# Per-bank, per-pair split of the q/k/v, output-projection, residual and feed-forward work across the slots of the five-engine pipeline

A Trainium2 kernel in raw Bass, reviewed for correctness before it was run.

## The reference

~~~python
import numpy as np
import jax
import jax.numpy as jnp
def _softmax(x, axis=-1):
    return jax.nn.softmax(x, axis=axis)
def _gelu(x):
    return jax.nn.gelu(x, approximate=True)
def _silu(x):
    return jax.nn.silu(x)
def _sigmoid(x):
    return jax.nn.sigmoid(x)
def _layernorm(x, axis=-1, eps=1e-05):
    m = jnp.mean(x, axis=axis, keepdims=True)
    v = jnp.var(x, axis=axis, keepdims=True)
    return (x - m) / jnp.sqrt(v + eps)
def _scatter_add(tgt, idx, src, axis=0):
    return tgt.at[idx].add(src)
def _segment_sum(src, seg, n):
    return jax.ops.segment_sum(src, seg, n)
kernel_name = 'mk_xattn_ffn_d1_seqx_r8_17efa5'
def setup_inputs(seed: int=0):
    np.random.seed(seed)
    _w = jnp.asarray
    def _rec_inputs():
        import jax
        import jax.numpy as jnp
        _rk = jax.random.key(seed)
        x = 7.22e-05 + 1 * jax.random.normal(jax.random.fold_in(_rk, 1), (32, 64, 512), jnp.float32)
        _lenS = 64 - jax.random.randint(jax.random.fold_in(_rk, 7), (32,), 0, max(1, 64 // 4) + 1, jnp.int32)
        _lenS2 = 64 - jax.random.randint(jax.random.fold_in(_rk, 8), (32,), 0, max(1, 64 // 4) + 1, jnp.int32)
        _ctx_4096P = jax.random.normal(jax.random.fold_in(_rk, 11), (32, 16, 512), jnp.float32)
        _ctx_4096c = jax.random.dirichlet(jax.random.fold_in(_rk, 511), 0.3 * jnp.ones((16,), jnp.float32), (32, 64))
        _ctx_4096t = jnp.einsum('bsk,bkd->bsd', _ctx_4096c, _ctx_4096P)
        _ctx_4096t = _ctx_4096t * jax.lax.rsqrt(jnp.mean(jnp.square(_ctx_4096t)) + 1e-12) * 0.953939
        ctx_4096 = 4.13588e-05 + 0.999923 * (_ctx_4096t + 0.3 * jax.random.normal(jax.random.fold_in(_rk, 611), (32, 64, 512), jnp.float32))
        return (x, ctx_4096)
    x, ctx_4096 = _rec_inputs()
    def _L0_xattn_setup():
        import jax, jax.numpy as jnp
        import numpy as np
        HEADS = 8
        WINDOW = 16
        def _pointwise(W, b, t):
            return jnp.einsum('oc,bct->bot', W, t) + b[None, :, None]
        key = jax.random.key(seed)
        ks = jax.random.split(key, 10)
        B, C, T = (4, 64, 512)
        s = 0.02
        return {'x': jax.random.normal(ks[0], (B, C, T), jnp.float32), 'cond': jax.random.normal(ks[1], (B, C, T), jnp.float32), 'Wq': jax.random.normal(ks[2], (C, C), jnp.float32) * s, 'bq': jnp.zeros((C,), jnp.float32), 'Wk': jax.random.normal(ks[3], (C, C), jnp.float32) * s, 'bk': jnp.zeros((C,), jnp.float32), 'Wv': jax.random.normal(ks[4], (C, C), jnp.float32) * s, 'bv': jnp.zeros((C,), jnp.float32), 'Wo': jax.random.normal(ks[5], (C, C), jnp.float32) * s, 'bo': jnp.zeros((C,), jnp.float32)}
    _L0_xattn_all = _L0_xattn_setup()
    _L0_xattn_in = {k: v for k, v in _L0_xattn_all.items() if k in ('Wq', 'bq', 'Wk', 'bk', 'Wv', 'bv', 'Wo', 'bo')}
    del _L0_xattn_all
    def _L0_ffn_setup():
        import jax, jax.numpy as jnp
        import numpy as np
        BITS = 4
        GROUP_SIZE = 128
        IN_FEATURES = 512
        OUT_FEATURES = 512
        BATCH, SEQ = (4, 256)
        def dequantize(qweight, qzeros, scales, g_idx, bits=BITS):
            pack = 32 // bits
            maxq = (1 << bits) - 1
            K = qweight.shape[0] * pack
            N = qweight.shape[1]
            ki = jnp.arange(K, dtype=jnp.int32)
            w = qweight[ki // pack] >> (ki % pack * bits)[:, None] & maxq
            ni = jnp.arange(N, dtype=jnp.int32)
            z = qzeros[:, ni // pack] >> (ni % pack * bits)[None, :] & maxq
            return (w - z[g_idx]).astype(scales.dtype) * scales[g_idx]
        key = jax.random.key(seed)
        k1, k2, k3, k4, k5 = jax.random.split(key, 5)
        n_groups = IN_FEATURES // GROUP_SIZE
        pack = 32 // BITS
        x = jax.random.normal(k1, (BATCH, SEQ, IN_FEATURES), dtype=jnp.float16)
        qweight = jax.random.randint(k2, (IN_FEATURES // 32 * BITS, OUT_FEATURES), 0, 2147483647, dtype=jnp.int32)
        qzeros = jax.random.randint(k3, (n_groups, OUT_FEATURES // 32 * BITS), 0, 2147483647, dtype=jnp.int32)
        scales = (jax.random.uniform(k4, (n_groups, OUT_FEATURES), dtype=jnp.float32) * 0.01 + 0.001).astype(jnp.float16)
        g_idx = jnp.arange(IN_FEATURES, dtype=jnp.int32) // GROUP_SIZE
        bias = jax.random.normal(k5, (OUT_FEATURES,), dtype=jnp.float16)
        return {'x': x, 'qweight': qweight, 'qzeros': qzeros, 'scales': scales, 'g_idx': g_idx, 'bias': bias}
    _L0_ffn_all = _L0_ffn_setup()
    _L0_ffn_in = {k: v for k, v in _L0_ffn_all.items() if k in ('qweight', 'qzeros', 'scales', 'g_idx', 'bias')}
    del _L0_ffn_all
    return {'x': x, 'ctx_4096': ctx_4096, 'L0_xattn_Wq': _L0_xattn_in['Wq'], 'L0_xattn_bq': _L0_xattn_in['bq'], 'L0_xattn_Wk': _L0_xattn_in['Wk'], 'L0_xattn_bk': _L0_xattn_in['bk'], 'L0_xattn_Wv': _L0_xattn_in['Wv'], 'L0_xattn_bv': _L0_xattn_in['bv'], 'L0_xattn_Wo': _L0_xattn_in['Wo'], 'L0_xattn_bo': _L0_xattn_in['bo'], 'L0_ffn_qweight': _L0_ffn_in['qweight'], 'L0_ffn_qzeros': _L0_ffn_in['qzeros'], 'L0_ffn_scales': _L0_ffn_in['scales'], 'L0_ffn_g_idx': _L0_ffn_in['g_idx'], 'L0_ffn_bias': _L0_ffn_in['bias']}
def reference(x, ctx_4096, L0_xattn_Wq, L0_xattn_bq, L0_xattn_Wk, L0_xattn_bk, L0_xattn_Wv, L0_xattn_bv, L0_xattn_Wo, L0_xattn_bo, L0_ffn_qweight, L0_ffn_qzeros, L0_ffn_scales, L0_ffn_g_idx, L0_ffn_bias):
    import jax
    import jax.numpy as jnp
    def _L0_xattn_ref(x, cond, Wq, bq, Wk, bk, Wv, bv, Wo, bo):
        import jax, jax.numpy as jnp
        import numpy as np
        HEADS = 8
        WINDOW = 16
        def _pointwise(W, b, t):
            return jnp.einsum('oc,bct->bot', W, t) + b[None, :, None]
        B, C, T = x.shape
        H, W = (HEADS, WINDOW)
        hd = C // H
        scale = hd ** (-0.5)
        pad_left = W // 2
        pad_right = W - pad_left - 1
        q = _pointwise(Wq, bq, x)
        k = _pointwise(Wk, bk, cond)
        v = _pointwise(Wv, bv, cond)
        k = jnp.pad(k, ((0, 0), (0, 0), (pad_left, pad_right)))
        v = jnp.pad(v, ((0, 0), (0, 0), (pad_left, pad_right)))
        idx = jnp.arange(T)[:, None] + jnp.arange(W)[None, :]
        k_win = k[:, :, idx].reshape(B, H, hd, T, W)
        v_win = v[:, :, idx].reshape(B, H, hd, T, W)
        qh = q.reshape(B, H, hd, T)
        dots = jnp.einsum('bhdt,bhdtw->bhtw', qh, k_win) * scale
        attn = jax.nn.softmax(dots, axis=-1)
        out = jnp.einsum('bhtw,bhdtw->bhdt', attn, v_win)
        out = out.reshape(B, C, T)
        return _pointwise(Wo, bo, out)
    def _L0_ffn_ref(x, qweight, qzeros, scales, g_idx, bias):
        import jax, jax.numpy as jnp
        import numpy as np
        BITS = 4
        GROUP_SIZE = 128
        IN_FEATURES = 512
        OUT_FEATURES = 512
        BATCH, SEQ = (4, 256)
        def dequantize(qweight, qzeros, scales, g_idx, bits=BITS):
            pack = 32 // bits
            maxq = (1 << bits) - 1
            K = qweight.shape[0] * pack
            N = qweight.shape[1]
            ki = jnp.arange(K, dtype=jnp.int32)
            w = qweight[ki // pack] >> (ki % pack * bits)[:, None] & maxq
            ni = jnp.arange(N, dtype=jnp.int32)
            z = qzeros[:, ni // pack] >> (ni % pack * bits)[None, :] & maxq
            return (w - z[g_idx]).astype(scales.dtype) * scales[g_idx]
        W = dequantize(qweight, qzeros, scales, g_idx)
        x2d = x.reshape(-1, x.shape[-1])
        out = jnp.matmul(x2d, W, preferred_element_type=jnp.float32)
        out = out.astype(jnp.float16).reshape(x.shape[:-1] + (W.shape[1],))
        out = out + bias
        return out.astype(x.dtype)
    x = x + _L0_xattn_ref(_layernorm(x, axis=-1), ctx_4096, L0_xattn_Wq, L0_xattn_bq, L0_xattn_Wk, L0_xattn_bk, L0_xattn_Wv, L0_xattn_bv, L0_xattn_Wo, L0_xattn_bo)
    x = x + _L0_ffn_ref(_layernorm(x, axis=-1), L0_ffn_qweight, L0_ffn_qzeros, L0_ffn_scales, L0_ffn_g_idx, L0_ffn_bias)
    return x
_drawn_inputs = setup_inputs
def setup_inputs(seed=0):
    import zlib
    import numpy as np
    out = dict(_drawn_inputs(seed))
    spreads = {'L0_xattn_bq': (0.0, 0.8),
     'L0_xattn_bk': (0.0, 2.0),
     'L0_xattn_bv': (0.0, 0.8),
     'L0_xattn_bo': (0.0, 0.302)}
    factors = {'ctx_4096': 6.214,
     'L0_xattn_Wq': 8.0,
     'L0_xattn_Wk': 8.0,
     'L0_xattn_Wv': 5.99,
     'L0_xattn_Wo': 3.916}
    for name, (base, spread) in spreads.items():
        noise = np.random.default_rng([zlib.crc32(name.encode()), seed]).standard_normal(out[name].shape)
        drawn = base * np.exp(spread * noise) if base else spread * noise
        out[name] = jnp.asarray(drawn.astype(out[name].dtype))
    for name, factor in factors.items():
        out[name] = (out[name] * factor).astype(out[name].dtype)
    return out
~~~

## The kernel before

This version passed the check below.

Parts that the change does not touch are left out, as marked.

~~~python
from contextlib import ExitStack
import concourse.bass as bass
from concourse import mybir
F32 = mybir.dt.float32
BF16 = mybir.dt.bfloat16
F16 = mybir.dt.float16
I32 = mybir.dt.int32
ALU = mybir.AluOpType
ACT = mybir.ActivationFunctionType
AX = mybir.AxisListType
P = 128
B, C, T = 32, 64, 512
H, WIN = 8, 16
HD = C // H
HH = H // 2
PAIRS = 2
NB = 2 * PAIRS
STEPS = B // NB
QB = 16
KB = 32
NU = T // QB
LEFT = WIN // 2
TP = (NU - 1) * QB + KB
OCT = 8
NQ = NU // 4
SLOTS = 8
GROUPS, IN_F, OUT_F = 4, 512, 512
NIB = 8
KC = IN_F // P
EPS = 1e-5
MASKED = -1e30
SUM_LAG, NORM_LAG = 1, 2
TURN_LAG, REST_LAG, VALUE_LAG = 4, 5, 6
S_BANKS = 3
LEVELS = 5
LAST_ON_BANK = {0: 6, 1: 7, 2: 5}
class Step:
# ... lines 38 to 40 left out
    def after(self, per, event=0):
        return self.i * (2 * per) + (self.k * per + event + 1)
    def before(self, per):
        return self.i * (2 * per) + self.k * per
    def shift(self, d):
        return Step(self.i, self.k + d)
def run_steps(eng, step):
# ... lines 48 to 55 left out
    step(Step(0, STEPS + 1), True, False, False, False)
def lagged(s, lag, cur, done, at):
    if s >= lag:
        return [(at, s - lag)] if cur else []
    return [(at.shift(-1), s - lag + SLOTS)] if done else []
def build(nc, x, ctx_in, wq, bq, wk, bk, wv, bv, wo, bo, qweight, qzeros, scales, g_idx, bias, out):
# ... lines 62 to 64 left out
    with ExitStack() as es:
        def sb(name, shape, dt=F32):
            return es.enter_context(nc.sbuf_tensor(name, shape, dt))
        def ps(name):
            return es.enter_context(nc.psum_tensor(name, [P, 512], F32))
        def sem(name):
            return es.enter_context(nc.semaphore(name))
# ... lines 72 to 171 left out
        x1_var = sem("x1_var")
        x1_rstd = sem("x1_rstd")
        xn_ready = sem("xn_ready")
        q_done = sem("q_done")
        k_done = sem("k_done")
        v_done = sem("v_done")
        q_out = sem("q_out")
        k_out = sem("k_out")
        v_out = sem("v_out")
        q_rest = sem("q_rest")
        k_rest = sem("k_rest")
# ... lines 183 to 198 left out
        att_ready = sem("att_ready")
        wo_done = sem("wo_done")
        x1_ready = sem("x1_ready")
        x2_ready = sem("x2_ready")
        x2_main = sem("x2_main")
# ... lines 204 to 206 left out
        ff_done = sem("ff_done")
        ff_out = sem("ff_out")
        ffb_ready = sem("ffb_ready")
        out_ready = sem("out_ready")
        N_LOADS = 2 * (2 + 2 + 4) + 6 + 2 * NB + 1 + KC + 3
# ... lines 212 to 220 left out
        def of_head(q, h):
            rows = slice(h * NB * HD, (h + 1) * NB * HD)
            return (att[rows, q, :, :].rearrange("p f (u t) -> p (f u) t", t=QB),
                    ps_o[rows, :].rearrange("p (a h t) -> p a h t", h=HH, t=QB)[:, :, h, :])
        block = es.enter_context(nc.Block())
        @block.sync
        def _(sp):
            def load(at):
                if at.k > 0:
                    sp.wait_ge(xn_ready, at.before(2))
                sp.dma_start(x_sb[:, :, :], x_row(at, x_v)).then_inc(x_in, 16)
                if at.k > 0:
                    sp.wait_ge(k_done, at.before(2))
                    sp.wait_ge(v_done, at.before(2))
                sp.dma_start(c_sb[:, :, :], x_row(at, ctx_v)).then_inc(c_in, 16)
            def load_residual(at):
                sp.wait_ge(x1_ready, at.before(2))
                sp.dma_start(xr_sb[:, :, :], x_row(at, x_v)).then_inc(xr_in, 16)
            def store(at):
                for pr in range(PAIRS):
                    sp.wait_ge(out_ready, at.after(2, pr))
                    sp.dma_start(x_row(at, out_v)[:, pr, :], x1[:, pr, :]).then_inc(stored[pr], 16)
            load(Step(0, 0))
            sp.wait_ge(setup_zeroed, 4)
            for b in range(2):
                r = slice(b * C, (b + 1) * C)
                sp.dma_start(wq_in[r, r], wq).then_inc(setup_loaded, 16)
                sp.dma_start(wk_in[r, r], wk).then_inc(setup_loaded, 16)
                for half in range(2):
                    rows = slice(half * 64 + b * 32, half * 64 + b * 32 + 32)
                    sp.dma_start(wv_in[rows, r], wv[half * 32:half * 32 + 32, :]).then_inc(setup_loaded, 16)
                    for pr in range(PAIRS):
                        cols = wo_in[r, 2 * pr + half, :].rearrange("p (h b c) -> p h b c", h=HH, b=NB)
                        sp.dma_start(cols[:, :, 2 * pr + b, :],
                                     wo[:, half * 32:half * 32 + 32].rearrange("o (h c) -> o h c", c=HD)
                                     ).then_inc(setup_loaded, 16)
            for b in range(2):
                r = slice(b * C, (b + 1) * C)
                sp.dma_start(bq_sb[r, :], bq.unsqueeze(1)).then_inc(setup_loaded, 16)
                sp.dma_start(bk_sb[r, :], bk.unsqueeze(1)).then_inc(setup_loaded, 16)
                sp.dma_start(bo_sb[r, :], bo.unsqueeze(1)).then_inc(setup_loaded, 16)
            for b in range(NB):
                for half in range(2):
                    sp.dma_start(bv_sb[b * 32:b * 32 + 32, half:half + 1],
                                 bv[half * 32:half * 32 + 32].unsqueeze(1)).then_inc(setup_loaded, 16)
            sp.dma_start(bias_sb[:, :], bias.unsqueeze(0).broadcast_to([P, OUT_F])).then_inc(setup_loaded, 16)
            for c in range(KC):
# ... lines 268 to 288 left out
            for pr in range(PAIRS):
                sp.wait_ge(stored[pr], 16 * STEPS)
        @block.gpsimd
        def _(pool):
# ... lines 293 to 297 left out
            pool.iota(t_i[:, :], pattern=[[0, H], [1, QB]], base=0, channel_multiplier=0).then_inc(iotas, 1)
            pool.memset(minus_half[:, :], -0.5).then_inc(half_ready, 1)
            pool.memset(eps[:, :], EPS).then_inc(half_ready, 1)
            pool.wait_ge(half_ready, 2)
            def root(at, mv, var_done, rs, rs_done):
                pool.wait_ge(var_done, at.after(2, 1))
                pool.tensor_tensor(rs[:, :], mv[:, :, 1], eps[:, :], ALU.add).then_inc(rs_done, 1)
                pool.wait_ge(rs_done, at.after(2, 0))
                pool.tensor_tensor(rs[:, :], rs[:, :], minus_half[:, :], ALU.pow).then_inc(rs_done, 1)
            def rest_of_pair(at, pr):
                pool.wait_ge(q_out, at.after(2, pr))
                if pr == 0:
                    pool.wait_ge(q_diag_ready, at.before(2))
                pool.tensor_tensor(q_parts[:, 1, pr, :], q32[:, :], q_parts[:, 0, pr, :],
                                   ALU.subtract).then_inc(q_rest, 1)
                pool.wait_ge(k_out, at.after(2, pr))
                real = slice(LEFT, LEFT + T)
                pool.tensor_tensor(k_parts[at.par][:, 1, pr, real], k32[:, :],
                                   k_parts[at.par][:, 0, pr, real], ALU.subtract).then_inc(k_rest, 1)
            def rest_of_v(at, part):
                pool.wait_ge(v_main, at.after(2, part))
                pool.tensor_tensor(half_of_blocks(v_parts[:, 1, :], part), half_of_blocks(vt32[:, :], part),
                                   half_of_blocks(v_parts[:, 0, :], part), ALU.subtract).then_inc(v_rest, 1)
            def sum_rows(at, k):
                pool.wait_ge(exped, at.after(8, k))
                src, width, lo = bank_of_probs(k), KB // 2, 0
                for level in range(LEVELS):
                    a, b = src[..., 0:width], src[..., width:2 * width]
                    if level:
                        pool.wait_ge(summing, at.after(8 * LEVELS, LEVELS * k + level - 1))
                    if level == LEVELS - 1:
                        if at.k > 0 or k >= 2:
                            pool.wait_ge(inverted, at.before(8) + k - 1)
                        dst = row_sum[:, k % 2, :].unsqueeze(2)
                    else:
                        dst = tree[:, :, lo:lo + width]
                        src = dst
                    if level == 0:
                        dst = dst.rearrange("p (u q) w -> p u q w", q=PAIRS)
                    pool.tensor_tensor(dst, a, b, ALU.add).then_inc(summing, 1)
                    lo += width
                    width //= 2
            def normalise(at, k):
                pool.wait_ge(inverted, at.after(8, k))
                src = bank_of_probs(k)
                inv = inv_sum[:, k % 2, :].rearrange("p (u q) -> p u q", q=PAIRS)
                pool.tensor_tensor(src, src, inv.unsqueeze(3).broadcast_to([P, OCT, PAIRS, KB]),
                                   ALU.mult).then_inc(normed, 1)
            def step(at, done2, done, cur, nxt):
                for s in range(SLOTS):
                    if nxt and s == 1:
                        root(at.shift(1), mean_var, x_var, rstd, x_rstd)
                    if done and s == 7:
                        root(at.shift(-1), mean_var2, x1_var, rstd2, x1_rstd)
                    for st, k in lagged(s, SUM_LAG, cur, done, at):
                        sum_rows(st, k)
                    for st, k in lagged(s, NORM_LAG, cur, done, at):
                        normalise(st, k)
                    if cur and s in (0, 5):
                        rest_of_v(at, s // 5)
                    if nxt and s in (3, 4):
                        rest_of_pair(at.shift(1), s - 3)
            root(Step(0, 0), mean_var, x_var, rstd, x_rstd)
            rest_of_pair(Step(0, 0), 0)
            rest_of_pair(Step(0, 0), 1)
            run_steps(pool, step)
        @block.scalar
        def _(act):
            act.wait_ge(setup_loaded, 16 * N_LOADS)
            def q_and_k_out(at, pr):
                act.wait_ge(q_done, at.after(2, pr))
                if not (at.k == 0 and pr == 0):
                    act.wait_ge(q_rest, at.before(2) + pr)
                if at.k > 0 and pr == 0:
                    act.wait_ge(q_diag_ready, at.before(2))
                act.activation(q32[:, :], ps_m[0][:, :], ACT.Identity, bias=bq_sb[:, 0:1])
                act.activation(q_parts[:, 0, pr, :], ps_m[0][:, :], ACT.Identity,
                               bias=bq_sb[:, 0:1]).then_inc(q_out, 1)
                act.wait_ge(k_done, at.after(2, pr))
                if not (at.k == 0 and pr == 0):
                    act.wait_ge(k_rest, at.before(2) + pr)
                act.activation(k32[:, :], ps_m[1][:, :], ACT.Identity, bias=bk_sb[:, 0:1])
                act.activation(k_parts[at.par][:, 0, pr, LEFT:LEFT + T], ps_m[1][:, :], ACT.Identity,
                               bias=bk_sb[:, 0:1]).then_inc(k_out, 1)
            def v_half_out(at, half):
                act.wait_ge(v_done, at.after(2, half))
                act.wait_ge(vt_ready, at.before(2))
                act.activation(v32[:, half, LEFT:LEFT + T], ps_m[half][:, :], ACT.Identity,
                               bias=bv_sb[:, half:half + 1]).then_inc(v_out, 1)
            def main_of_v(at, part):
                if part == 0:
# ... lines 389 to 400 left out
            def main_of_probs(at, q):
                act.wait_ge(turned, at.after(8, q))
                if at.k > 0 or q >= 2:
                    act.wait_ge(valued, at.before(8) + q - 1)
                act.activation(pt[:, q % 2, 0, :, :],
                               ps_t[q % 2][:, :].rearrange("p (u c) -> p u c", c=P), ACT.Copy).then_inc(p_main, 1)
            def take_out(at, q):
                act.wait_ge(valued, at.after(8, q))
                if q == 0:
                    act.wait_ge(wo_done, at.before(2))
                for h in range(HH):
                    op = act.activation(*of_head(q, h), ACT.Copy)
                op.then_inc(att_ready, 1)
            def main_of_x2(at, pr):
                act.wait_ge(x2_ready, at.after(2, pr))
                if at.k > 0:
                    act.wait_ge(ft_done, at.shift(-1).after(2, pr))
                act.activation(x2_parts[:, pr, 0, :], x2[:, pr, :], ACT.Copy).then_inc(x2_main, 1)
            def x2_turned_out(at, pr):
                act.wait_ge(ft_done, at.after(2, pr))
                if at.k > 0:
                    act.wait_ge(ff_done, at.shift(-1).after(2, pr))
                act.activation(x2t[:, pr, :], ps_m[pr][:, :].bitcast(F16), ACT.Copy).then_inc(ft_out, 1)
            def ffn_out(at, pr):
                act.wait_ge(ff_done, at.after(2, pr))
                if at.k > 0:
                    act.wait_ge(ffb_ready, at.shift(-1).after(2, pr))
                act.activation(ff16[:, pr, :], ps_m[pr][:, :], ACT.Copy).then_inc(ff_out, 1)
            def step(at, done2, done, cur, nxt):
                for s in range(SLOTS):
                    if cur and s in (0, 2):
                        main_of_v(at, s // 2)
                    if done2 and s in (1, 2):
                        for pr in range(PAIRS):
                            (x2_turned_out if s == 1 else ffn_out)(at.shift(-2), pr)
                    if nxt and s in (3, 4):
                        q_and_k_out(at.shift(1), s - 3)
                    if nxt and s == 5:
                        v_half_out(at.shift(1), 0)
                        v_half_out(at.shift(1), 1)
                    if cur:
                        exp_bank(at, s)
                    for st, q in lagged(s, TURN_LAG, cur, done, at):
                        main_of_probs(st, q)
                    for st, q in lagged(s, VALUE_LAG, cur, done, at):
                        take_out(st, q)
                    if done and s == 7:
                        main_of_x2(at.shift(-1), 0)
                        main_of_x2(at.shift(-1), 1)
            q_and_k_out(Step(0, 0), 0)
            q_and_k_out(Step(0, 0), 1)
            v_half_out(Step(0, 0), 0)
            v_half_out(Step(0, 0), 1)
            run_steps(act, step)
        @block.vector
        def _(dve):
            done = [0]
            def in_order(instruction):
                done[0] += 1
                instruction.then_inc(consts, 1)
                dve.wait_ge(consts, done[0])
            for par in range(2):
                in_order(dve.memset(k_parts[par][:, :, :, :], 0.0))
# ... lines 464 to 483 left out
            in_order(dve.tensor_scalar(hi_f[:, :], t_f[:, 0:KB], float(WIN - 1), MASKED, ALU.is_gt, ALU.mult))
            in_order(dve.tensor_tensor(lo_f[:, :], lo_f[:, :], hi_f[:, :], ALU.add))
            in_order(dve.tensor_copy(window[:, :, :], lo_f[:, :].unsqueeze(1).broadcast_to([P, 16, KB])))
            dve.wait_ge(setup_loaded, 16 * N_LOADS)
# ... lines 488 to 495 left out
            in_order(dve.tensor_scalar(neg, g, 0.0, float(GROUPS), ALU.is_lt, ALU.mult))
            in_order(dve.tensor_tensor(g, g, neg, ALU.add))
            in_order(dve.tensor_scalar(g, g, 0.0, float(GROUPS - 1), ALU.max, ALU.min))
            in_order(dve.tensor_scalar(hot_h[0:GROUPS, :], g, part_f[0:GROUPS, 0:1], None, ALU.is_equal))
            hot_at = done[0]
            in_order(dve.tensor_tensor(nib_i[:, :], word_i[:, :],
                                       shift_i[:, 0:1].broadcast_to([P, KC * OUT_F]),
# ... lines 503 to 508 left out
                in_order(dve.tensor_tensor(lev_h[:, cols], nib_f[:, cols], ps_t[0][:, :], ALU.subtract))
                dve.wait_ge(setup_pe, 2 * c + 2)
                in_order(dve.tensor_tensor(w_ffn[:, c, :], lev_h[:, cols], ps_t[1][:, :], ALU.mult))
            dve.wait_ge(setup_pe, 2 * KC + 1)
            for n, tile in enumerate((wq_t, wk_t, wv_t)):
                dve.tensor_copy(tile[:, :], ps_m[0][:, n * P:(n + 1) * P]).then_inc(wt_copied, 1)
            dve.wait_ge(setup_pe, 2 * KC + 2)
            dve.tensor_copy(wo_t[:, :, :], ps_m[1][:, :].rearrange("p (n c) -> p n c", c=P)).then_inc(wt_copied, 1)
            assert hot_at == HOT_AT, hot_at
            def moments(at, src, st, stats_done, mv, var_done):
                for pr in range(PAIRS):
                    dve.bn_stats(st[:, pr, :], src[:, pr, :]).then_inc(stats_done, 1)
                dve.wait_ge(stats_done, at.after(2, 1))
                dve.memset(gate[:, :], 0.0)
                for pr in range(PAIRS):
                    dve.bn_aggr(mv[:, pr, :], st[:, pr, :]).then_inc(var_done, 1)
            def normed_rows(at, src, dst, mv, rs, ready):
                for pr in range(PAIRS):
                    dve.tensor_scalar(dst[:, pr, :], src[:, pr, :], mv[:, pr, 0:1], rs[:, pr:pr + 1],
                                      ALU.subtract, ALU.mult).then_inc(ready, 1)
            def moments_x(at):
                dve.wait_ge(x_in, at.before(16) + 16)
                moments(at, x_sb, stats, x_stats, mean_var, x_var)
            def norm_x(at):
                dve.wait_ge(x_rstd, at.after(2, 1))
                dve.wait_ge(q_done, at.before(2))
                normed_rows(at, x_sb, xn, mean_var, rstd, xn_ready)
            def q_diagonals(at, pr):
                dve.wait_ge(q_rest, at.after(2, pr))
                if at.k >= 2 and pr == 0:
                    dve.wait_ge(scored, at.shift(-1).before(8))
                src = q_parts[:, :, pr, :].rearrange("p a (u t) -> p a u t", t=QB)
                dst = q_diag[at.par][:, :, :, :].rearrange("p (a q u) h t -> p a q u h t", a=2, q=PAIRS)
                for h in range(H):
                    op = dve.tensor_scalar(dst[:, :, pr, :, h, :], src, head_of_row[:, h:h + 1], None, ALU.mult)
                op.then_inc(q_diag_ready, 1)
            def turn_v(at, half):
                dve.wait_ge(v_out, at.after(2, half))
                if half == 0:
                    dve.wait_ge(v_rest, at.before(2))
                keys = v32[:, half, :]
                src = bass.AP(keys.tensor, keys.offset, [keys.ap[0], [QB, NU], [1, KB]])
                dst = vt32[:, half * NU * KB:(half + 1) * NU * KB].rearrange("p (u c) -> p u c", c=KB)
                dve.transpose(dst, src).then_inc(vt_ready, 1)
            def v_diagonals(at, part, batches):
                if batches[0] == 0:
                    dve.wait_ge(v_rest, at.after(2, part))
                    dve.wait_ge(valued, at.before(8) - (4 if part == 0 and at.k else 0))
                blocks = slice(part * NU // 2, (part + 1) * NU // 2)
                src = v_parts[:, :, :].rearrange("p a (f u h c) -> p (a f) u h c", f=2, h=HH, c=HD)[:, :, blocks]
                for b in batches:
                    op = dve.tensor_scalar(v_diag[:, :, blocks, :, b, :], src, batch_of_row[:, b:b + 1], None, ALU.mult)
                if batches[-1] == NB - 1:
                    op.then_inc(v_diag_ready, 1)
# ... lines 563 to 567 left out
            def invert(at, k):
                dve.wait_ge(summing, at.after(8 * LEVELS, LEVELS * k + LEVELS - 1))
                if at.k > 0 or k >= 2:
                    dve.wait_ge(normed, at.before(8) + k - 1)
                dve.reciprocal(inv_sum[:, k % 2, :], row_sum[:, k % 2, :]).then_inc(inverted, 1)
            def rest_of_probs(at, q):
                dve.wait_ge(p_main, at.after(8, q))
                dve.tensor_tensor(pt[:, q % 2, 1, :, :], ps_t[q % 2][:, :].rearrange("p (u c) -> p u c", c=P),
                                  pt[:, q % 2, 0, :, :], ALU.subtract).then_inc(p_rest, 1)
            def residual(at):
                dve.wait_ge(xr_in, at.before(16) + 16)
                for pr in range(PAIRS):
                    dve.wait_ge(wo_done, at.after(2, pr))
                    dve.wait_ge(stored[pr], at.before(16))
                    dve.scalar_tensor_tensor(x1[:, pr, :], ps_m[pr][:, :], bo_sb[:, 0:1], xr_sb[:, pr, :],
                                             ALU.add, ALU.add).then_inc(x1_ready, 1)
            def moments_x1(at):
                dve.wait_ge(x1_ready, at.after(2, 1))
                moments(at, x1, stats2, x1_stats, mean_var2, x1_var)
            def norm_x1(at):
                dve.wait_ge(x1_rstd, at.after(2, 1))
                normed_rows(at, x1, x2, mean_var2, rstd2, x2_ready)
            def rest_of_x2(at, pr):
                dve.wait_ge(x2_main, at.after(2, pr))
                dve.wait_ge(x2_ready, at.after(2, pr))
                dve.tensor_tensor(x2_parts[:, pr, 1, :], x2[:, pr, :], x2_parts[:, pr, 0, :],
                                  ALU.subtract).then_inc(x2_rest, 1)
            def outputs(at, pr):
                dve.wait_ge(ff_out, at.after(2, pr))
                dve.wait_ge(out_ready, at.before(2) + pr)
                dve.tensor_tensor(ffb[:, :], ff16[:, pr, :], bias_sb[:, :], ALU.add).then_inc(ffb_ready, 1)
                dve.wait_ge(ffb_ready, at.after(2, pr))
                dve.tensor_tensor(x1[:, pr, :], x1[:, pr, :], ffb[:, :], ALU.add).then_inc(out_ready, 1)
            def step(at, done2, done, cur, nxt):
                for s in range(SLOTS):
                    if cur:
                        maxima(at, s)
                    for st, q in lagged(s, REST_LAG, cur, done, at):
                        rest_of_probs(st, q)
                    for st, k in lagged(s, SUM_LAG, cur, done, at):
                        invert(st, k)
                    if nxt and s == 0:
                        moments_x(at.shift(1))
                    if done2 and s == 0:
                        rest_of_x2(at.shift(-2), 0)
                        rest_of_x2(at.shift(-2), 1)
                    if nxt and s == 1:
                        norm_x(at.shift(1))
                    if done and s in (0, 1):
                        v_diagonals(at.shift(-1), 1, (range(0, 1), range(1, NB))[s])
                    if cur and s in (2, 3):
                        v_diagonals(at, 0, (range(0, 2), range(2, NB))[s - 2])
                    if done2 and s in (2, 3):
                        outputs(at.shift(-2), s - 2)
                    if nxt and s in (4, 5):
                        q_diagonals(at.shift(1), s - 4)
                    if done and s == 6:
                        residual(at.shift(-1))
                        moments_x1(at.shift(-1))
                    if done and s == 7:
                        norm_x1(at.shift(-1))
                    if nxt and s == 7:
                        turn_v(at.shift(1), 0)
                        turn_v(at.shift(1), 1)
            first = Step(0, 0)
            moments_x(first)
            norm_x(first)
            q_diagonals(first, 0)
            q_diagonals(first, 1)
            turn_v(first, 0)
            turn_v(first, 1)
            run_steps(dve, step)
        @block.tensor
        def _(pe):
            pe.wait_ge(consts, HOT_AT)
            for c in range(KC):
                hot = hot_h[0:GROUPS, c * P:(c + 1) * P]
                if c:
                    pe.wait_ge(consts, HOT_AT + 3 + 2 * (c - 1) + 1)
                pe.matmul(ps_t[0][:, :], hot, z_h[0:GROUPS, :], start=True, stop=True).then_inc(setup_pe, 1)
                if c:
                    pe.wait_ge(consts, HOT_AT + 3 + 2 * (c - 1) + 2)
                pe.matmul(ps_t[1][:, :], hot, s_h[0:GROUPS, :], start=True, stop=True).then_inc(setup_pe, 1)
            pe.wait_ge(setup_loaded, 16 * N_LOADS)
            for n, tile in enumerate((wq_in, wk_in, wv_in)):
                last = pe.transpose(ps_m[0][:, n * P:(n + 1) * P], tile[:, :], ident[:, :])
            last.then_inc(setup_pe, 1)
            for n in range(4):
                last = pe.transpose(ps_m[1][:, n * P:(n + 1) * P], wo_in[:, n, :], ident[:, :])
            last.then_inc(setup_pe, 1)
            pe.wait_ge(wt_copied, 4)
            def project_q_k(at, pr):
                pe.wait_ge(xn_ready, at.after(2, pr))
                if pr == 0 and at.k > 0:
                    pe.wait_ge(v_out, at.before(2))
                    if at.k > 2:
                        pe.wait_ge(ff_out, at.shift(-2).before(2))
                if pr == 1:
                    pe.wait_ge(q_out, at.after(2, 0))
                pe.matmul(ps_m[0][:, :], wq_t[:, :], xn[:, pr, :], start=True, stop=True).then_inc(q_done, 1)
                if pr == 0:
                    pe.wait_ge(c_in, at.before(16) + 16)
                if pr == 1:
                    pe.wait_ge(k_out, at.after(2, 0))
                pe.matmul(ps_m[1][:, :], wk_t[:, :], c_sb[:, pr, :],
                          start=True, stop=True).then_inc(k_done, 1)
            def project_v(at, half):
                pe.wait_ge(k_out if half else q_out, at.after(2, 1))
                for pr in range(PAIRS):
                    last = pe.matmul(ps_m[half][pr * 64:pr * 64 + 64, :], wv_t[:, half * 64:half * 64 + 64],
                                     c_sb[:, pr, :], start=True, stop=True)
                last.then_inc(v_done, 1)
            def scores(at, k):
                octet, side = k // 2, k % 2
                bank = ps_s[k % S_BANKS]
# ... lines 683 to 690 left out
                pe.matmul(bank[:, :], row_pick[rows, :],
                          window[rows, :, :].rearrange("p c w -> p (c w)"),
                          start=True, stop=False, skip_group_check=True)
                for u in range(OCT):
                    for pr in range(PAIRS):
                        blk = octet * OCT + u
                        cell = (u * PAIRS + pr) * KB
                        for qp, kp in ((0, 0), (0, 1), (1, 0)):
                            last = pe.matmul(bank[:, cell:cell + KB],
                                             q_diag[at.par][rows, (qp * PAIRS + pr) * NU + blk, :, :]
                                             .rearrange("p h t -> p (h t)"),
                                             k_parts[at.par][rows, kp, pr, blk * QB:blk * QB + KB],
                                             start=False, stop=False, skip_group_check=True)
                last.then_inc(scored, 1)
            def shift_scores(at, k):
                pe.wait_ge(maxed, at.after(8, k))
                pe.matmul(ps_s[k % S_BANKS][:, :].rearrange("p (c w) -> p c w", w=KB), minus_ident[:, :],
                          row_max[:, k % S_BANKS, :].unsqueeze(2).broadcast_to([P, 16, KB]),
                          start=False, stop=True, skip_group_check=True).then_inc(shifted, 1)
            def turn_probs(at, q):
                pe.wait_ge(normed, at.after(8, 2 * (q // 2) + 1))
                if at.k > 0 or q >= 2:
                    pe.wait_ge(p_rest, at.before(8) + q - 1)
                for j in range(4):
                    last = pe.transpose(ps_t[q % 2][:, j * P:(j + 1) * P],
                                        probs[:, q // 2, 4 * (q % 2) + j, :, :].rearrange("p b w -> p (b w)"),
                                        ident[:, :])
                last.then_inc(turned, 1)
            def values(at, q):
                if q in (0, NQ // 2):
                    pe.wait_ge(v_diag_ready, at.after(2, q // (NQ // 2)))
                pe.wait_ge(p_rest, at.after(8, q))
                if at.k > 0 or q > 0:
                    pe.wait_ge(att_ready, at.before(8) + q)
                for half in range(2):
                    for j in range(4):
                        cell = (half * 4 + j) * 64
                        terms = ((0, 0), (0, 1), (1, 0))
                        for n, (vp, pp) in enumerate(terms):
                            last = pe.matmul(ps_o[:, cell:cell + 64],
                                             v_diag[:, vp * 2 + half, 4 * q + j, :, :, :]
                                             .rearrange("p h b c -> p (h b c)"),
                                             pt[:, q % 2, pp, j, half * 64:half * 64 + 64],
                                             start=n == 0, stop=n == len(terms) - 1)
                last.then_inc(valued, 1)
            def project_out(at, nxt):
                pe.wait_ge(att_ready, at.after(8, NQ - 1))
                if nxt:
                    pe.wait_ge(v_out, at.shift(2).after(2, 1))
                else:
                    pe.wait_ge(ff_out, at.before(2))
                for pr in range(PAIRS):
                    for half in range(2):
                        last = pe.matmul(ps_m[pr][:, :], wo_t[:, 2 * pr + half, :],
                                         att[:, :, half, :], start=half == 0, stop=half == 1)
                    last.then_inc(wo_done, 1)
            def turn_x2(at, pr):
                pe.wait_ge(x2_rest, at.after(2, pr))
                for part in range(2):
                    for c in range(KC):
                        n = part * KC + c
                        last = pe.transpose(ps_m[pr][:, :].bitcast(F16)[:, n * P:(n + 1) * P],
                                            x2_parts[:, pr, part, c * P:(c + 1) * P], ident16[:, :])
                last.then_inc(ft_done, 1)
            def feed_forward(at, pr):
                pe.wait_ge(ft_out, at.after(2, pr))
                for n in range(2 * KC):
                    last = pe.matmul(ps_m[pr][:, :], x2t[:, pr, n * P:(n + 1) * P], w_ffn[:, n % KC, :],
                                     start=n == 0, stop=n == 2 * KC - 1)
                last.then_inc(ff_done, 1)
            def step(at, done2, done, cur, nxt):
                for s in range(SLOTS):
                    for st, q in lagged(s, VALUE_LAG, cur, done, at):
                        values(st, q)
                    if cur:
                        shift_scores(at, s)
                    for st, q in lagged(s, TURN_LAG, cur, done, at):
                        turn_probs(st, q)
                    if cur and s < SLOTS - 1:
                        scores(at, s + 1)
                    if nxt and s == SLOTS - 1:
                        scores(at.shift(1), 0)
                    if done2 and s in (0, 1):
                        for pr in range(PAIRS):
                            (turn_x2 if s == 0 else feed_forward)(at.shift(-2), pr)
                    if nxt and s in (2, 3):
                        project_q_k(at.shift(1), s - 2)
                    if nxt and s == 4:
                        project_v(at.shift(1), 0)
                        project_v(at.shift(1), 1)
                    if done and s == 5:
                        project_out(at.shift(-1), nxt)
            first = Step(0, 0)
            project_q_k(first, 0)
            project_q_k(first, 1)
            project_v(first, 0)
            project_v(first, 1)
            scores(first, 0)
            run_steps(pe, step)
HOT_AT = 3 + 19 + 1 + NIB + 1 + 5
_INS = ['x', 'ctx_4096', 'L0_xattn_Wq', 'L0_xattn_bq', 'L0_xattn_Wk', 'L0_xattn_bk', 'L0_xattn_Wv', 'L0_xattn_bv',
        'L0_xattn_Wo', 'L0_xattn_bo', 'L0_ffn_qweight', 'L0_ffn_qzeros', 'L0_ffn_scales', 'L0_ffn_g_idx',
        'L0_ffn_bias']
def kernel(**inputs):
# ... lines 795 to 800 left out
    for name in _INS:
        a = _np.ascontiguousarray(inputs[name])
        arrays[f"in_{name}"] = a
        args.append(nc.dram_tensor(f"in_{name}", a.shape, _mybir.dt.from_np(a.dtype), kind="ExternalInput").ap())
    result = nc.dram_tensor("result", (B, C, T), F32, kind="ExternalOutput").ap()
# ... lines 806 to 809 left out
~~~

## The change

The change spreads work that used to sit in one slot over neighbouring slots. The q and k projections, the two v halves, the output projection, the residual with its statistics, and the second half of the feed-forward each get their own slot. Waits on the two shared banks `ps_m[0]` and `ps_m[1]` become per bank through `bank_free` and the `pr` arguments, so one bank can move on while the other is still being read. The x2 copy on the scalar engine moves to the start of the next step, and the second layernorm root moves behind the row sums on the pool engine, so that no engine queue stalls early.

~~~diff
--- before.py
+++ after.py
@@ -303,14 +303,15 @@
                 pool.wait_ge(var_done, at.after(2, 1))
                 pool.tensor_tensor(rs[:, :], mv[:, :, 1], eps[:, :], ALU.add).then_inc(rs_done, 1)
                 pool.wait_ge(rs_done, at.after(2, 0))
                 pool.tensor_tensor(rs[:, :], rs[:, :], minus_half[:, :], ALU.pow).then_inc(rs_done, 1)
-            def rest_of_pair(at, pr):
+            def rest_of_q(at, pr):
                 pool.wait_ge(q_out, at.after(2, pr))
                 if pr == 0:
                     pool.wait_ge(q_diag_ready, at.before(2))
                 pool.tensor_tensor(q_parts[:, 1, pr, :], q32[:, :], q_parts[:, 0, pr, :],
                                    ALU.subtract).then_inc(q_rest, 1)
+            def rest_of_k(at, pr):
                 pool.wait_ge(k_out, at.after(2, pr))
                 real = slice(LEFT, LEFT + T)
                 pool.tensor_tensor(k_parts[at.par][:, 1, pr, real], k32[:, :],
                                    k_parts[at.par][:, 0, pr, real], ALU.subtract).then_inc(k_rest, 1)
@@ -346,34 +347,38 @@
             def step(at, done2, done, cur, nxt):
                 for s in range(SLOTS):
                     if nxt and s == 1:
                         root(at.shift(1), mean_var, x_var, rstd, x_rstd)
-                    if done and s == 7:
-                        root(at.shift(-1), mean_var2, x1_var, rstd2, x1_rstd)
                     for st, k in lagged(s, SUM_LAG, cur, done, at):
                         sum_rows(st, k)
                     for st, k in lagged(s, NORM_LAG, cur, done, at):
                         normalise(st, k)
-                    if cur and s in (0, 5):
-                        rest_of_v(at, s // 5)
+                    if done and s == 7:
+                        root(at.shift(-1), mean_var2, x1_var, rstd2, x1_rstd)
+                    if cur and s in (0, 6):
+                        rest_of_v(at, s // 6)
                     if nxt and s in (3, 4):
-                        rest_of_pair(at.shift(1), s - 3)
+                        rest_of_q(at.shift(1), s - 3)
+                    if nxt and s in (4, 5):
+                        rest_of_k(at.shift(1), s - 4)
             root(Step(0, 0), mean_var, x_var, rstd, x_rstd)
-            rest_of_pair(Step(0, 0), 0)
-            rest_of_pair(Step(0, 0), 1)
+            for pr in range(PAIRS):
+                rest_of_q(Step(0, 0), pr)
+                rest_of_k(Step(0, 0), pr)
             run_steps(pool, step)
         @block.scalar
         def _(act):
             act.wait_ge(setup_loaded, 16 * N_LOADS)
-            def q_and_k_out(at, pr):
+            def q_taken_out(at, pr):
                 act.wait_ge(q_done, at.after(2, pr))
                 if not (at.k == 0 and pr == 0):
                     act.wait_ge(q_rest, at.before(2) + pr)
                 if at.k > 0 and pr == 0:
                     act.wait_ge(q_diag_ready, at.before(2))
                 act.activation(q32[:, :], ps_m[0][:, :], ACT.Identity, bias=bq_sb[:, 0:1])
                 act.activation(q_parts[:, 0, pr, :], ps_m[0][:, :], ACT.Identity,
                                bias=bq_sb[:, 0:1]).then_inc(q_out, 1)
+            def k_taken_out(at, pr):
                 act.wait_ge(k_done, at.after(2, pr))
                 if not (at.k == 0 and pr == 0):
                     act.wait_ge(k_rest, at.before(2) + pr)
                 act.activation(k32[:, :], ps_m[1][:, :], ACT.Identity, bias=bk_sb[:, 0:1])
@@ -427,29 +432,33 @@
                     act.wait_ge(ffb_ready, at.shift(-1).after(2, pr))
                 act.activation(ff16[:, pr, :], ps_m[pr][:, :], ACT.Copy).then_inc(ff_out, 1)
             def step(at, done2, done, cur, nxt):
                 for s in range(SLOTS):
+                    if done2 and s == 0:
+                        main_of_x2(at.shift(-2), 0)
+                        main_of_x2(at.shift(-2), 1)
                     if cur and s in (0, 2):
                         main_of_v(at, s // 2)
-                    if done2 and s in (1, 2):
-                        for pr in range(PAIRS):
-                            (x2_turned_out if s == 1 else ffn_out)(at.shift(-2), pr)
+                    if done2 and s == 1:
+                        x2_turned_out(at.shift(-2), 0)
+                        x2_turned_out(at.shift(-2), 1)
+                    if done2 and s in (2, 3):
+                        ffn_out(at.shift(-2), s - 2)
                     if nxt and s in (3, 4):
-                        q_and_k_out(at.shift(1), s - 3)
-                    if nxt and s == 5:
-                        v_half_out(at.shift(1), 0)
-                        v_half_out(at.shift(1), 1)
+                        q_taken_out(at.shift(1), s - 3)
+                    if nxt and s in (4, 5):
+                        k_taken_out(at.shift(1), s - 4)
+                    if nxt and s in (5, 6):
+                        v_half_out(at.shift(1), s - 5)
                     if cur:
                         exp_bank(at, s)
                     for st, q in lagged(s, TURN_LAG, cur, done, at):
                         main_of_probs(st, q)
                     for st, q in lagged(s, VALUE_LAG, cur, done, at):
                         take_out(st, q)
-                    if done and s == 7:
-                        main_of_x2(at.shift(-1), 0)
-                        main_of_x2(at.shift(-1), 1)
-            q_and_k_out(Step(0, 0), 0)
-            q_and_k_out(Step(0, 0), 1)
+            for pr in range(PAIRS):
+                q_taken_out(Step(0, 0), pr)
+                k_taken_out(Step(0, 0), pr)
             v_half_out(Step(0, 0), 0)
             v_half_out(Step(0, 0), 1)
             run_steps(act, step)
         @block.vector
@@ -514,11 +523,11 @@
                 dve.tensor_copy(tile[:, :], ps_m[0][:, n * P:(n + 1) * P]).then_inc(wt_copied, 1)
             dve.wait_ge(setup_pe, 2 * KC + 2)
             dve.tensor_copy(wo_t[:, :, :], ps_m[1][:, :].rearrange("p (n c) -> p n c", c=P)).then_inc(wt_copied, 1)
             assert hot_at == HOT_AT, hot_at
-            def moments(at, src, st, stats_done, mv, var_done):
-                for pr in range(PAIRS):
-                    dve.bn_stats(st[:, pr, :], src[:, pr, :]).then_inc(stats_done, 1)
+            def statistics(pr, src, st, stats_done):
+                dve.bn_stats(st[:, pr, :], src[:, pr, :]).then_inc(stats_done, 1)
+            def aggregate(at, st, stats_done, mv, var_done):
                 dve.wait_ge(stats_done, at.after(2, 1))
                 dve.memset(gate[:, :], 0.0)
                 for pr in range(PAIRS):
                     dve.bn_aggr(mv[:, pr, :], st[:, pr, :]).then_inc(var_done, 1)
@@ -527,9 +536,11 @@
                     dve.tensor_scalar(dst[:, pr, :], src[:, pr, :], mv[:, pr, 0:1], rs[:, pr:pr + 1],
                                       ALU.subtract, ALU.mult).then_inc(ready, 1)
             def moments_x(at):
                 dve.wait_ge(x_in, at.before(16) + 16)
-                moments(at, x_sb, stats, x_stats, mean_var, x_var)
+                for pr in range(PAIRS):
+                    statistics(pr, x_sb, stats, x_stats)
+                aggregate(at, stats, x_stats, mean_var, x_var)
             def norm_x(at):
                 dve.wait_ge(x_rstd, at.after(2, 1))
                 dve.wait_ge(q_done, at.before(2))
                 normed_rows(at, x_sb, xn, mean_var, rstd, xn_ready)
@@ -573,18 +584,20 @@
             def rest_of_probs(at, q):
                 dve.wait_ge(p_main, at.after(8, q))
                 dve.tensor_tensor(pt[:, q % 2, 1, :, :], ps_t[q % 2][:, :].rearrange("p (u c) -> p u c", c=P),
                                   pt[:, q % 2, 0, :, :], ALU.subtract).then_inc(p_rest, 1)
-            def residual(at):
-                dve.wait_ge(xr_in, at.before(16) + 16)
-                for pr in range(PAIRS):
-                    dve.wait_ge(wo_done, at.after(2, pr))
-                    dve.wait_ge(stored[pr], at.before(16))
-                    dve.scalar_tensor_tensor(x1[:, pr, :], ps_m[pr][:, :], bo_sb[:, 0:1], xr_sb[:, pr, :],
-                                             ALU.add, ALU.add).then_inc(x1_ready, 1)
-            def moments_x1(at):
-                dve.wait_ge(x1_ready, at.after(2, 1))
-                moments(at, x1, stats2, x1_stats, mean_var2, x1_var)
+            def residual(at, pr):
+                if pr == 0:
+                    dve.wait_ge(xr_in, at.before(16) + 16)
+                dve.wait_ge(wo_done, at.after(2, pr))
+                dve.wait_ge(stored[pr], at.before(16))
+                dve.scalar_tensor_tensor(x1[:, pr, :], ps_m[pr][:, :], bo_sb[:, 0:1], xr_sb[:, pr, :],
+                                         ALU.add, ALU.add).then_inc(x1_ready, 1)
+            def moments_x1(at, pr):
+                dve.wait_ge(x1_ready, at.after(2, pr))
+                statistics(pr, x1, stats2, x1_stats)
+                if pr == PAIRS - 1:
+                    aggregate(at, stats2, x1_stats, mean_var2, x1_var)
             def norm_x1(at):
                 dve.wait_ge(x1_rstd, at.after(2, 1))
                 normed_rows(at, x1, x2, mean_var2, rstd2, x2_ready)
             def rest_of_x2(at, pr):
@@ -620,16 +633,15 @@
                     if done2 and s in (2, 3):
                         outputs(at.shift(-2), s - 2)
                     if nxt and s in (4, 5):
                         q_diagonals(at.shift(1), s - 4)
-                    if done and s == 6:
-                        residual(at.shift(-1))
-                        moments_x1(at.shift(-1))
+                    if done and s in (6, 7):
+                        residual(at.shift(-1), s - 6)
+                        moments_x1(at.shift(-1), s - 6)
+                    if nxt and s in (6, 7):
+                        turn_v(at.shift(1), s - 6)
                     if done and s == 7:
                         norm_x1(at.shift(-1))
-                    if nxt and s == 7:
-                        turn_v(at.shift(1), 0)
-                        turn_v(at.shift(1), 1)
             first = Step(0, 0)
             moments_x(first)
             norm_x(first)
             q_diagonals(first, 0)
@@ -655,23 +667,27 @@
             for n in range(4):
                 last = pe.transpose(ps_m[1][:, n * P:(n + 1) * P], wo_in[:, n, :], ident[:, :])
             last.then_inc(setup_pe, 1)
             pe.wait_ge(wt_copied, 4)
-            def project_q_k(at, pr):
+            def bank_free(at, pr):
+                if at.k > 0:
+                    pe.wait_ge(v_out, at.shift(-1).after(2, pr))
+                if at.k > 2:
+                    pe.wait_ge(ff_out, at.shift(-3).after(2, pr))
+            def project_q(at, pr):
                 pe.wait_ge(xn_ready, at.after(2, pr))
-                if pr == 0 and at.k > 0:
-                    pe.wait_ge(v_out, at.before(2))
-                    if at.k > 2:
-                        pe.wait_ge(ff_out, at.shift(-2).before(2))
-                if pr == 1:
+                if pr == 0:
+                    bank_free(at, 0)
+                else:
                     pe.wait_ge(q_out, at.after(2, 0))
                 pe.matmul(ps_m[0][:, :], wq_t[:, :], xn[:, pr, :], start=True, stop=True).then_inc(q_done, 1)
+            def project_k(at, pr):
                 if pr == 0:
                     pe.wait_ge(c_in, at.before(16) + 16)
-                if pr == 1:
+                    bank_free(at, 1)
+                else:
                     pe.wait_ge(k_out, at.after(2, 0))
-                pe.matmul(ps_m[1][:, :], wk_t[:, :], c_sb[:, pr, :],
-                          start=True, stop=True).then_inc(k_done, 1)
+                pe.matmul(ps_m[1][:, :], wk_t[:, :], c_sb[:, pr, :], start=True, stop=True).then_inc(k_done, 1)
             def project_v(at, half):
                 pe.wait_ge(k_out if half else q_out, at.after(2, 1))
                 for pr in range(PAIRS):
                     last = pe.matmul(ps_m[half][pr * 64:pr * 64 + 64, :], wv_t[:, half * 64:half * 64 + 64],
@@ -732,19 +748,18 @@
                                              .rearrange("p h b c -> p (h b c)"),
                                              pt[:, q % 2, pp, j, half * 64:half * 64 + 64],
                                              start=n == 0, stop=n == len(terms) - 1)
                 last.then_inc(valued, 1)
-            def project_out(at, nxt):
+            def project_out(at, pr, nxt):
                 pe.wait_ge(att_ready, at.after(8, NQ - 1))
                 if nxt:
-                    pe.wait_ge(v_out, at.shift(2).after(2, 1))
+                    pe.wait_ge(v_out, at.shift(2).after(2, pr))
                 else:
-                    pe.wait_ge(ff_out, at.before(2))
-                for pr in range(PAIRS):
-                    for half in range(2):
-                        last = pe.matmul(ps_m[pr][:, :], wo_t[:, 2 * pr + half, :],
-                                         att[:, :, half, :], start=half == 0, stop=half == 1)
-                    last.then_inc(wo_done, 1)
+                    pe.wait_ge(ff_out, at.shift(-1).after(2, pr))
+                for half in range(2):
+                    last = pe.matmul(ps_m[pr][:, :], wo_t[:, 2 * pr + half, :],
+                                     att[:, :, half, :], start=half == 0, stop=half == 1)
+                last.then_inc(wo_done, 1)
             def turn_x2(at, pr):
                 pe.wait_ge(x2_rest, at.after(2, pr))
                 for part in range(2):
                     for c in range(KC):
@@ -769,21 +784,25 @@
                     if cur and s < SLOTS - 1:
                         scores(at, s + 1)
                     if nxt and s == SLOTS - 1:
                         scores(at.shift(1), 0)
-                    if done2 and s in (0, 1):
-                        for pr in range(PAIRS):
-                            (turn_x2 if s == 0 else feed_forward)(at.shift(-2), pr)
+                    if done2 and s == 0:
+                        turn_x2(at.shift(-2), 0)
+                        turn_x2(at.shift(-2), 1)
+                    if done2 and s in (1, 2):
+                        feed_forward(at.shift(-2), s - 1)
                     if nxt and s in (2, 3):
-                        project_q_k(at.shift(1), s - 2)
-                    if nxt and s == 4:
-                        project_v(at.shift(1), 0)
-                        project_v(at.shift(1), 1)
-                    if done and s == 5:
-                        project_out(at.shift(-1), nxt)
+                        project_q(at.shift(1), s - 2)
+                    if nxt and s in (3, 4):
+                        project_k(at.shift(1), s - 3)
+                    if nxt and s in (4, 5):
+                        project_v(at.shift(1), s - 4)
+                    if done and s in (5, 6):
+                        project_out(at.shift(-1), s - 5, nxt)
             first = Step(0, 0)
-            project_q_k(first, 0)
-            project_q_k(first, 1)
+            for pr in range(PAIRS):
+                project_q(first, pr)
+                project_k(first, pr)
             project_v(first, 0)
             project_v(first, 1)
             scores(first, 0)
             run_steps(pe, step)
~~~

## The check

The check is the build for the chip, then a run in the instruction-level simulator with its race detector on. The run must end, and the outputs must be finite and agree with the reference within bounds. The ways it can end:

A. it passes
B. a data race: two accesses to the same memory (SBUF, PSUM or DRAM) that nothing orders, a PSUM bank conflict among them
C. a semaphore race: a wait that different increments can meet, or an increment or clear that is not ordered with a wait and can change what the wait sees
D. deadlock or hang: instructions wait on each other for ever, whether the build finds the cycle, the simulator stops, or the run times out
E. NaN or inf turns up in an output or on the way
F. wrong values: finite, but they differ from the reference by more than the check allows
G. a read of memory that was never written or still holds another tile's data, or an access out of bounds
H. the build refuses the kernel: no space, an operand or instruction that the hardware rules do not allow, or a check of the builder such as low-precision accumulation
I. the chip stops the program with an error

## The review, before the run

Notation: at step t the code handles t+1 (`nxt`), t (`cur`), t-1 (`done`) and t-2 (`done2`).

**PSUM banks `ps_m`.** The Trainium skill's PSUM page makes two engines on one bank an error, so each hand-over needs a semaphore.
- Bank 0 order on PE is turn_x2(t-2,0), feed_forward(t-2,0), project_q(t+1,0), project_q(t+1,1), project_v(t+1,0), project_out(t-1,0).
- The hand-overs are `x2_rest`, `ft_out`, `bank_free(at, 0)`, `q_out` after(2,0), `q_out` after(2,1) and `v_out` at.shift(2).after(2,0).
- Bank 1 mirrors this with `bank_free(at, 1)` and `k_out`.
- `bank_free` numbers: at = t+1, so shift(-3) is t-2 and shift(-1) is t. For at=1 and 2 no feed-forward has run and only v is pending. At at=3 the `> 2` guard opens for ff_out(0).
- Steps 7 and 8 have no `nxt`. project_out waits `at.shift(-1).after(2, pr)`, which is ff_out(t-2,pr), the last reader.
- The next turn_x2 is held by x2_rest, which follows both residuals through the second norm.

**Deadlock, the main risk of a reordering.**
- PE slot 6 ends with project_out(t-1,1). ACT slot 6 ends with take_out(t,0), which waits `wo_done` at.before(2), both pairs. project_out(t-1,1) needs att_ready(t-1,7) from ACT slot 5 and v_out(t+1,1) from the start of ACT slot 6. Both precede take_out, so there is no cycle.
- values(t,0) comes earlier in PE slot 6 and needs only att_ready(t-1,7). values(t,1) follows in slot 7.
- DVE slot 7: invert(t,6) needs the pool's sum_rows(t,6), and x1_var now comes later in the same DVE slot. A root left ahead of sum_rows would lock; the diff moves it behind sum_rows and normalise.
- DVE slot 6 turn_v(t+1,0) waits `v_rest` at.before(2), including rest_of_v(t,1), now in pool slot 6. Pool slot 6 needs exped(t,5) and inverted(t,4), both from slot 5.
- The chain project_k(t+1,0) in PE 3, k_taken_out in ACT 4, rest_of_k in pool 4, project_k(1) in PE 4, k_taken_out(1) in ACT 5, project_v(1) in PE 5, v_half_out(1) in ACT 6 only goes forward.
- main_of_x2(t-2) opens ACT slot 0. It needs x2_ready from DVE slot 7 of step t-1, which needs nothing from ACT step t. DVE slot 0 rest_of_x2 follows it.

**Reused SBUF buffers.**
- `x2_parts`: `if at.k > 0` could be false inside the loop, because shift(-2) may reach k=0 with i>0 (`run_steps` is partly hidden). Then the `ft_done` wait disappears. ACT has already waited ft_done(t-3,pr) in x2_turned_out one step earlier, so the write stays ordered.
- `x2`: norm_x1 overwrites it after rest_of_x2 on DVE waited `x2_main`.
- `att`: take_out waits for both `wo_done`.
- `xr_sb`: the load waits both x1_ready, and pair 1 runs after pair 0's `xr_in` wait.
- `x1`: each pair waits its own `stored[pr]`.
- `q32` and `k32`: the `before(2) + pr` waits are kept for each.
- `vt32` and `v32`: the `v_rest` and `vt_ready` waits are kept.
- `stats2`: each bn_stats waits its own x1_ready. aggregate waits for both stats, and norm waits `x1_rstd`. That matters because the skill's VectorE page says program order alone does not make such a read safe.

**Counts.** Per step, q_out, k_out, v_out, k_rest, wo_done, x1_ready and x2_main each still rise by 2, from one engine, in pr order. main_of_x2 runs in steps 2 to 9, hence in 8 steps. `s // 6` gives parts 0 and 1.

**Prologue, shapes, numerics.** The prologue alternates q and k exactly as before. Operands and arithmetic are unchanged, and every renamed helper has its callers updated.

**Least trusted.** The hidden waits in `scores`. k_rest(t+1,1) now comes in pool slot 5, after normalise(t,3), so an indirect order would be lost. The prologue's scores(first,0) has no other way to see k_rest, so an explicit wait must exist there.

Chances: A 90%, B 4%, C 1%, D 3%, E 0.3%, F 0.7%, G 0.3%, H 0.5%, I 0.2%.

Forecast: A

## The result

The version passed the check.

## Which parts matter

Each of these was run through the same check:

- the change without its part at lines 659 to 785 (from `def project_q_k(at, pr):`) of the kernel before: passed the check

## Why

Apart from left-out lines, among them those named under what is not settled, the printed lines order the banks and buffers that the change touched. The waits below are written for step t, with `nxt` = t+1, `done` = t-1 and `done2` = t-2.

**Banks `ps_m[0]` and `ps_m[1]`.** The old `project_q_k` let pair 0 of q wait for both halves of v and both feed-forward reads. Program order on PE then covered bank 1 as well.

The new `project_q` of pair 0 waits for the readers of bank 0, and `project_k` has its own call, `bank_free(at, 1)`. For at = 3 the numbers are `v_out` ≥ 5 and `ff_out` ≥ 1 before q writes bank 0. They are `v_out` ≥ 6 and `ff_out` ≥ 2 before k writes bank 1.

That call names the readers of bank 1 directly. As the slots stand it is a second cover: `project_q(t+1,1)`, ahead of `project_k(t+1,0)` in PE slot 3, waits `q_out` of pair 0, and on ACT `v_half_out(t,1)` and `ffn_out(t-2,1)`, the latter now one slot later, stand before that `q_taken_out(t+1,0)` (dropping the call was not run). While there is a next step, `project_out` writes bank `pr` after `pe.wait_ge(v_out, at.shift(2).after(2, pr))`, the last reader of that bank; otherwise it waits `ff_out` of step t-2. The next `turn_x2` is held by `x2_rest`, which DVE raises only after both residuals.

**Pool slot 7 against DVE slot 7.** On DVE, `invert(t,6)` stands before `moments_x1(t-1,1)`, which raises the second `x1_var`. On pool, `sum_rows(t,6)` now stands before `root(t-1)`.
- `invert(t,6)` waits for `sum_rows(t,6)`, and `root` waits for `x1_var`, so the chain runs forward.
- Had `root` stayed first, as before the change, it would wait for `x1_var` behind `invert(t,6)`. That `invert` would wait for the row sums behind `root`, which is a cycle (not run).

**`rest_of_v(t,1)` against `turn_v(t+1,0)`.** On pool, part 1 sits in slot 6, before slot 7's `root`. On DVE, `turn_v(t+1,0)` sits in slot 6, before the `x1_var` of slot 7, and waits with `dve.wait_ge(v_rest, at.before(2))`. Putting part 1 behind `root` in slot 7 would close a loop through `x1_var` (not run).

**ACT slot 6 against PE slot 6.** On ACT, `v_half_out(t+1,1)` stands before `take_out(t,0)`. On PE, `values(t,0)` stands before `project_out(t-1,1)`. `take_out` waits for `wo_done` of both pairs. `project_out(t-1,1)` needs only `v_out` from the start of that ACT slot and `att_ready(t-1,7)` from slot 5. With `v_half_out` behind `take_out` the two would lock (not run).

**`x2_parts`.** `main_of_x2` is now called with `at.shift(-2)`, so `if at.k > 0` may skip its `ft_done` wait. That is harmless, because one step earlier `x2_turned_out` waited `ft_done` for the same pair on the same engine. `x2` itself is safe from ACT's read in `main_of_x2` because `rest_of_x2` waits `x2_main` on DVE before the next `norm_x1`.

**Statistics.** `statistics` of each pair follows its own `x1_ready` wait. `aggregate` waits for both `stats_done` increments before `bn_aggr` reads them.

**What the run with a part left out shows.** With the old PE code and the new code on the pool, scalar and vector engines, the check also passed. The PE split is therefore not needed to make the other moves safe. This fits the code: the old PE waits cover the same readers and are merely wider.

**What is not settled.** The new PE code over the old other engines was not run. The waits at the head of `scores` and the body of `run_steps` are left out above, so the order of `k_rest` before `scores` is known only from the pass. Whether the change makes the kernel faster is not shown.

## On a chip

No run on a chip is shown. The code's semaphores should hold the order at other engine speeds, but any hole in the bank hand-overs would cost more there: the Trainium skill's PSUM page says a collision on a bank and quadrant ends with status 1004 and can give wrong data.

## The review in hindsight

The forecast was right. Two steps decided it. One was the slot-7 check, "A root left ahead of sum_rows would lock; the diff moves it behind sum_rows and normalise". The other was working out `bank_free` for at = 1, 2 and 3. The remark on `if at.k > 0` in `main_of_x2` also found a wait that might vanish and the earlier wait that replaces it.

One sentence was loose: "values(t,0) comes earlier in PE slot 6 and needs only att_ready(t-1,7)". The code also waits `v_diag_ready` of part 0 and `p_rest(t,0)`. Both come from earlier DVE slots (3 and 5), so the conclusion stands. The least-trusted place, `k_rest` before `scores`, was argued from the prologue, and the pass agrees with it.

## What to carry to other kernels

When one wait that covered two banks is split into a wait per bank, check what orders the second bank's writer after that bank's readers, since program order behind the first wait may no longer supply it. When work moves to a later slot on one engine, list every engine's queue for that slot in code order and look for a waiter that now stands ahead of what its holder needs. When a helper is called with a different step offset, recheck its first-trip guards and find what orders the access if a guard drops the wait.
